# A change to a kernel

A Trainium2 kernel in raw Bass. Each change is traced through the code before it is run; then its result is given, and at the end why.

## The inputs

The reference program's inputs, by name, type and shape:

~~~text
x: float32 [32, 64, 1024]
itok_B_0_15: int32 [32]
itok_B_8_3872: int32 [32]
L0_cond_weights: float32 [16, 64, 64]
L0_ffn_qweight: int32 [1024, 768]
L0_ffn_weight_scale: float32 [1024, 1]
L0_ffn_weight_zero_point: float32 [1024, 1]
L0_ffn_bias: float32 [1024]
L1_cond_log_dt: float32 [64]
L1_cond_C: float32 [64, 64, 2]
L1_cond_log_A_real: float32 [64, 64]
L1_cond_A_imag: float32 [64, 64]
L1_cond_D: float32 [64]
L1_ffn_qweight: int32 [8, 1024, 32]
L1_ffn_lut4: float32 [1024, 16]
L1_ffn_lut8: float32 [1024, 256]
L1_ffn_bias: float32 [1024]
~~~

## The kernel

This version passes the check below. Parts that the changes do not touch are left out, as marked.

~~~python
import math
import concourse.bass as bass
from concourse import mybir
def adaln_ffn_kernel(nc, x, cond_id, length, cond_w, q0, scale0, zero0, bias0,
                     log_dt, cmat, log_a_real, a_imag, dvec, q1, lut4, lut8, bias1, out):
    F32, F32R, BF16 = mybir.dt.float32, mybir.dt.float32r, mybir.dt.bfloat16
    I32, U16, U8 = mybir.dt.int32, mybir.dt.uint16, mybir.dt.uint8
    ALU, ACT = mybir.AluOpType, mybir.ActivationFunctionType
    ds = bass.ds
    B, C, T = x.shape
    NST = a_imag.shape[1]
    P = 128
    ROWS = B * C
    NR = ROWS // P
    KT = T // P
    GRP = q0.shape[1] // 3
    O = T
    NG = O // 8
    BLK = T // P
    GH = 4
    NGH = C // GH
    CG, NCH = 12, 10
    LAST = NG - CG * NCH
    LW = 17
    TILES = NR + 1
    PAD_ID = 2 * ROWS
    THR = float(2.0 ** 12 + 2.0 ** -11)
    MAGIC = 1.5 * 2.0 ** 23
    TAU = 2.0 * math.pi
    kpad = nc.dram_tensor("kpad", [C, P + T], F32).ap()
    x1_dram = nc.dram_tensor("x1_dram", [ROWS, T], F32).ap()
    xc_dram = nc.dram_tensor("xc_dram", [ROWS, T], F32).ap()
    ids_dram = nc.dram_tensor("ids_dram", [TILES * P, 1], I32).ap()
    used = [(nc.sbuf_base + 31) // 32 * 32]
    def region(nbytes):
        at = used[0]
        used[0] += nbytes
        return at
    def at(name, shape, dt, offset):
        return nc.alloc_sbuf_tensor_at(name, shape, dt, offset=offset)
    r_const = region(6 * 1024)
    r_main = region(64 * 1024)
    r_weights = region(32 * 1024)
    r_work = region(41 * 1024)
    r_table = region(62 * 1024)
    assert used[0] <= nc.sbuf_usable_end, (used[0], nc.sbuf_usable_end)
    def packer(start, size):
        pos = [start]
        def put(name, shape, dt):
            n = 1
            for s in shape[1:]:
                n *= s
            n *= {F32: 4, F32R: 4, I32: 4, BF16: 2, U16: 2, U8: 1}[dt]
            n = (n + 31) // 32 * 32
            t = at(name, shape, dt, pos[0])
            pos[0] += n
            assert pos[0] <= start + size, name
            return t
        return put
# ... lines 60 to 63 left out
    before = const("before", [P, P], F32)
# ... lines 65 to 79 left out
    d_sb = const("d_sb", [1, C], F32)
    ids_sb = const("ids_sb", [P, TILES], I32)
    gather_id = const("gather_id", [P, TILES], I32)
    table_off = const("table_off", [1, TILES], I32)
    codes_i = at("codes_i", [P, 8, 4, GRP], I32, r_main)
    codes_b = at("codes_b", [P, 8, 4 * GRP], BF16, r_main + 32 * 1024)
    kt = [at(f"kt{n}", [P, C, 32], F32, r_main + n * 8192) for n in range(8)]
    x1t = at("x1t", [P, C, BLK, B], F32, r_main)
    w1 = at("w1", [P, 2, KT, O], F32, r_main)
    q_t = at("q_t", [P, KT, O], F32R, r_weights)
    toep = at("toep", [P, 8, T], F32, r_weights)
    onehot = [at(f"onehot{h}", [P, CG, 8, 64], BF16, r_weights + h * 12288) for h in range(2)]
    ffn = packer(r_weights, 32 * 1024)
    xg = [ffn(f"xg{u}", [P, T], F32) for u in range(2)]
    x1g = [ffn(f"x1g{u}", [P, T], F32) for u in range(2)]
    xct = [ffn(f"xct{u}", [P, T], F32) for u in range(2)]
    yo = [ffn(f"yo{u}", [P, T], F32) for u in range(2)]
    work = packer(r_work, 41 * 1024)
    raw0 = work("raw0", [P, 8, 3 * GRP], I32)
    nat = [work(f"nat{n}", [C, NST], F32) for n in range(24)]
    nat2 = [work(f"nat2_{n}", [C, 2 * NST], F32) for n in range(4)]
    par = [work(f"par{n}", [P, C], F32) for n in range(4)]
    iota_m = work("iota_m", [P, 32], F32)
    natc = work("natc", [C, NST, 2], F32)
    logs, exps, expo, frac_ = [work(n, [C, NST + 1], F32) for n in ("logs", "exps", "expo", "frac_")]
    expo_i = work("expo_i", [C, NST + 1], I32)
    work = packer(r_work, 41 * 1024)
    yt = [work(f"yt{u}", [P, BLK, GH * B], F32) for u in range(2)]
    xr = [work(f"xr{u}", [P, T], F32) for u in range(2)]
    mask_row = work("mask_row", [P, T], F32)
    bits = work("bits", [P, 4, KT * P], BF16)
    rep_words = work("rep_words", [P, 4, 16 * 32], I32)
    plane_words = work("plane_words", [P, 4, 32], I32)
    code8 = work("code8", [P, KT, NG], U8)
    junk_c = work("junk_c", [P, T], BF16)
    iota_t = yt[0]
    work = packer(r_work, 41 * 1024)
    bd = [work(f"bd{u}", [P, 3, CG, 8 * LW], BF16) for u in range(2)]
    leaf_mask = [work(f"leaf_mask{u}", [P, 4, CG, 8], U8) for u in range(2)]
    bias1_bc = work("bias1_bc", [P, O], F32)
    sm = [work(f"sm{n}", [P, NGH], F32) for n in range(8)]
    sc = [work(f"sc{n}", [P, 1], F32) for n in range(3)]
    si = [work(f"si{n}", [P, 1], I32) for n in range(2)]
    slots = work("slots", [P, NGH], I32)
    rowid = work("rowid", [P, NGH], I32)
    elem_f = work("elem_f", [P, NGH], F32)
# ... lines 126 to 142 left out
    MC = KT * 4 * CG * 8
# ... lines 144 to 149 left out
    ps = nc.alloc_psum_tensor("ps", [P, 8, 512], F32)
    def banks(a, n=2):
        return ps[:, a:a + n, :].rearrange("p a n -> p (a n)")
    def sem(name):
        return nc.alloc_semaphore(name)
# ... lines 155 to 168 left out
    xb_ok = sem("xb_ok")
    h_mm = sem("h_mm")
    h_hi = sem("h_hi")
    h_lo = sem("h_lo")
    main0 = sem("main0")
    x1_ok = sem("x1_ok")
    x1_tr = sem("x1_tr")
    x1t_ok = sem("x1t_ok")
    st_x1 = [sem(f"st_x1{u}") for u in range(2)]
    ld_t = [sem(f"ld_t{u}") for u in range(2)]
    conv_mm = sem("conv_mm")
    yt_ok = sem("yt_ok")
    row_tr = sem("row_tr")
    xr_ok = sem("xr_ok")
    norm_ok = sem("norm_ok")
    st_xc = [sem(f"st_xc{u}") for u in range(2)]
    ld_words = sem("ld_words")
    ld_rep = sem("ld_rep")
    bits_ok = sem("bits_ok")
# ... lines 188 to 200 left out
    bd_ok = sem("bd_ok")
    oh_ok = sem("oh_ok")
    leaves = sem("leaves")
    mask_cp = sem("mask_cp")
    picked = sem("picked")
    w_ok = sem("w_ok")
    ld_b1 = sem("ld_b1")
    gat = [sem(f"gat{u}") for u in range(2)]
    gat1 = [sem(f"gat1{u}") for u in range(2)]
    xc_tr = sem("xc_tr")
    xct_ok = sem("xct_ok")
    res_ok = sem("res_ok")
    main1 = sem("main1")
    yo_ok = sem("yo_ok")
    st_out = [sem(f"st_out{u}") for u in range(2)]
    def pairs(eng, n, step):
        step(0, 0)
        step(1, 1)
        with eng.Fori(1, n // 2 - 1) as i:
            step(2 * i, 0)
            step(2 * i + 1, 1)
        step(n - 2, 0)
        step(n - 1, 1)
    def is_int(v):
        return isinstance(v, int)
    def wait_pos(eng, s, v):
        if not is_int(v) or v > 0:
            eng.wait_ge(s, v)
    def group_rows(dram, g, hh):
        return dram.rearrange("(b c) t -> c b t", c=C)[ds(GH * g + hh, 1), :, :].rearrange("a b t -> (a b) t")
    block = nc.Block()
    with block:
        @block.sync
        def _(sp):
# ... lines 235 to 247 left out
            def load_x(r, u):
                sp.dma_start(xt[u][:], x.rearrange("b c t -> (b c) t")[ds(r * P, P), :]).then_inc(ld_x[u], 16)
                for b2 in range(2):
                    which = sp.value_load(cond_sb[0:1, ds(2 * r + b2, 1)], min_val=0, max_val=cond_w.shape[0] - 1)
                    sp.dma_start(wbd[b2 * C:(b2 + 1) * C, u, b2 * C:(b2 + 1) * C],
                                 cond_w[ds(which, 1), :, :].rearrange("a c d -> (a c) d")).then_inc(ld_w[u], 16)
            sp.wait_ge(ld_small, 16 * (7 + GH))
            sp.wait_ge(consts, 1)
            load_x(0, 0)
# ... lines 257 to 260 left out
            def layer0(r, u):
                if not is_int(r) or r < NR - 2:
                    sp.wait_ge(h_mm, r + 1)
                    sp.wait_ge(xb_ok, r + 1)
                    load_x(r + 2, u)
                sp.wait_ge(x1_ok, r + 1)
                sp.dma_start(x1_dram[ds(r * P, P), :], x1[u][:]).then_inc(st_x1[u], 16)
            pairs(sp, NR, layer0)
            def load_toep(g, u):
                for hh in range(GH):
                    src = kpad[ds(GH * g + hh, 1), :]
                    src = bass.AP(tensor=src.tensor, offset=src.offset, ap=[[1, P], [1, T]])
                    sp.dma_start(toep[:, GH * u + hh, :], src).then_inc(ld_t[u], 16)
            sp.wait_ge(kp_dma, 16)
            sp.wait_ge(kp_zero, 16)
            sp.wait_ge(main0, NR)
            load_toep(0, 0)
            load_toep(1, 1)
            def conv_io(g, u):
                if not is_int(g) or g < NGH - 2:
                    sp.wait_ge(conv_mm, g + 1)
                    load_toep(g + 2, u)
                sp.wait_ge(xr_ok, g + 1)
                for hh in range(GH):
                    sp.dma_start(group_rows(xc_dram, g, hh), xr[u][hh * B:(hh + 1) * B, :]).then_inc(st_xc[u], 16)
            pairs(sp, NGH, conv_io)
            sp.wait_ge(conv_mm, NGH)
            sp.dma_start(lut_nat[:], lut8.rearrange("(a g) c -> g a c", a=8)).then_inc(ld_lut, 16)
            sp.dma_start(lut4_nat[:], lut4.rearrange("(a g) c -> g a c", a=8)).then_inc(ld_lut, 16)
            sp.wait_ge(norm_ok, NGH)
            sp.wait_ge(sel_ok, 8)
            for u in range(2):
                sp.wait_ge(st_xc[u], 16 * GH * NGH // 2)
            sp.dma_start(bias1_bc[:], bass.AP(tensor=bias1.tensor, offset=0, ap=[[0, P], [1, O]])).then_inc(ld_b1, 16)
        @block.gpsimd
        def _(pool):
            g = nc.gpsimd
            def eye(t, base, mult, cmp, fill, src=None):
                g.affine_select(out=t, in_=t, compare_op=cmp, fill=fill, base=base, pattern=[[mult, P]],
                                channel_multiplier=1)
# ... lines 301 to 334 left out
            def layer0(r, u):
                pool.wait_ge(ld_x[u], 8 * (r + 2 - u))
                wait_pos(pool, x1_ok, r - 1)
                g.tensor_tensor(xb[u][:], xt[u][:], bias0_bc[:], ALU.add).then_inc(xb_ok, 1)
            pairs(pool, NR, layer0)
            def load_words(i):
                wait_pos(pool, code_mm, i)
                wait_pos(pool, pack_ok, i)
                pool.dma_start(plane_words[:], q1[4:8, ds(i * P, P), :].rearrange("k g w -> g k w")).then_inc(ld_words, 16)
                for a in range(8):
                    src = q1[0:4, ds(a * P + i * 16, 16), :]
                    src = bass.AP(tensor=src.tensor, offset=src.offset, ap=[[0, 16], [O * 32, 4], [1, 16 * 32]])
                    pool.dma_start(rep_words[16 * a:16 * a + 16, :, :], src).then_inc(ld_rep, 16)
            load_words(0)
            with pool.Fori(1, 8) as i:
# ... lines 350 to 352 left out
            for u in range(2):
                pool.wait_ge(st_xc[u], 16 * GH * NGH // 2)
            for q in range(GH):
                g.iota(rowid[q * B:(q + 1) * B, :], pattern=[[GH, NGH]], base=q, channel_multiplier=C)
# ... lines 357 to 365 left out
            for k in range(NGH):
                pool.indirect_dma_start(ids_dram[:, :], bass.IndirectOffsetOnAxis(ap=slots[:, k:k + 1], axis=0),
                                        rowid[:, k:k + 1], None,
                                        bounds_check=TILES * P - 1, oob_is_err=False).then_inc(ids_sc, 16)
            def block_diag(c, u, n):
                if not is_int(c) or c >= 2:
                    pool.wait_ge(leaves, KT * (c - 1))
                for part in range(3):
                    last = g.tensor_tensor(
                        bd[u][:, part, 0:n, :].rearrange("p k (a l) -> p k a l", a=8),
                        lutc[:, part, ds(CG * c, n), :].unsqueeze(2).to_broadcast([P, n, 8, LW]),
                        own_block[:].unsqueeze(1).unsqueeze(3).to_broadcast([P, n, 8, LW]), ALU.mult)
                last.then_inc(bd_ok, 1)
            pool.wait_ge(lut_ok, 1)
            block_diag(0, 0, CG)
            block_diag(1, 1, CG)
            pool.wait_ge(ids_sc, 16 * NGH)
            pool.dma_start(ids_sb[:], ids_dram.rearrange("(t p) a -> p (t a)", p=P),
                           allow_slow_non_contiguous=True).then_inc(ids_ld, 16)
            with pool.Fori(1, NCH // 2) as i:
                block_diag(2 * i, 0, CG)
                block_diag(2 * i + 1, 1, CG)
            block_diag(NCH, 0, LAST)
            pool.wait_ge(rank, 4)
            pool.wait_ge(leaves, KT * (NCH + 1))
            pool.wait_ge(ld_b1, 16)
            def gather_xc(k, u):
                pool.indirect_dma_start(xg[u][:], None, xc_dram[:, :],
                                        bass.IndirectOffsetOnAxis(ap=gather_id[:, k:k + 1], axis=0),
                                        bounds_check=ROWS - 1, oob_is_err=False).then_inc(gat[u], 16)
            def gather_x1(k, u):
                pool.indirect_dma_start(x1g[u][:], None, x1_dram[:, :],
                                        bass.IndirectOffsetOnAxis(ap=gather_id[:, k:k + 1], axis=0),
                                        bounds_check=ROWS - 1, oob_is_err=False).then_inc(gat1[u], 16)
            for u in range(2):
                pool.wait_ge(st_x1[u], 16 * NR // 2)
            for k in range(2):
                gather_xc(k, k)
                gather_x1(k, k)
            for k in range(TILES):
# ... lines 406 to 409 left out
                pool.wait_ge(gat1[u], 16 * (k // 2 + 1))
                g.tensor_tensor(x1g[u][:], x1g[u][:], bias1_bc[:], ALU.add).then_inc(res_ok, 1)
                pool.wait_ge(yo_ok, k + 1)
                pool.indirect_dma_start(out.rearrange("b c t -> (b c) t"),
                                        bass.IndirectOffsetOnAxis(ap=ids_sb[:, k:k + 1], axis=0),
                                        yo[u][:], None, bounds_check=ROWS - 1, oob_is_err=False).then_inc(st_out[u], 16)
                if k + 2 < TILES:
                    gather_x1(k + 2, u)
            pool.wait_ge(st_out[0], 16 * ((TILES + 1) // 2))
            pool.wait_ge(st_out[1], 16 * (TILES // 2))
        @block.scalar
        def _(act):
# ... lines 422 to 430 left out
            a.activation(codes_b[:].rearrange("p t k -> p (t k)"), codes_i[:].rearrange("p t v k -> p (t v k)"),
                         ACT.Copy, bias=-32.0).then_inc(act_pre, 1)
            with act.Fori(0, 4) as i:
                for u in range(2):
                    act.wait_ge(qt_mm, 2 * i + u + 1)
                    a.activation(q_t[:, :, ds((2 * i + u) * P, P)],
                                 banks(2 * u).rearrange("p (k n) -> p k n", n=P), ACT.Copy).then_inc(qt_ev, 1)
            act.wait_ge(dve_pre, 4)
            a.activation(kt[6][:], kt[0][:], ACT.Exp, scale=32.0)
# ... lines 440 to 443 left out
            act.wait_ge(pe_pre, 2)
            a.activation(kt[0][0:32, :, :], banks(0, 4)[0:32, :].rearrange("p (h m) -> p h m", m=32)[:, :, ::-1], ACT.Copy).then_inc(act_pre, 1)
            def x_sum(r, u):
                act.drain()
                act.wait_ge(ld_x[u], 8 * (r + 2 - u))
                wait_pos(act, h_mm, r - 1)
                a.activation(junk[:], xt[u][:], ACT.Copy, accum_out=xsum[:, u:u + 1]).then_inc(xsum_ok, 1)
            def high_part(r, u):
                act.wait_ge(h_mm, r + 1)
                wait_pos(act, main0, r - 1)
                a.activation(ht[u][0][:].rearrange("p k r -> p (k r)"), banks(0), ACT.Copy).then_inc(h_hi, 1)
            x_sum(0, 0)
            high_part(0, 0)
            def layer0(r, u):
                if not is_int(r) or r < NR - 1:
                    x_sum(r + 1, 1 - u)
                    high_part(r + 1, 1 - u)
            pairs(act, NR, layer0)
            def norms(g, u):
                act.drain()
                act.wait_ge(xr_ok, g + 1)
                a.activation(junk_c[:], xr[u][:], ACT.Square, accum_out=norm_new[:, u:u + 1])
                act.drain()
                a.activation(norm2[:, ds(g, 1)], norm_new[:, u:u + 1], ACT.Copy).then_inc(norm_ok, 1)
            def copy_out(g, u):
                act.wait_ge(conv_mm, g + 1)
                wait_pos(act, row_tr, g - 1)
                for hh in range(GH):
                    last = a.activation(yt[u][:, :, hh * B:(hh + 1) * B],
                                        banks(2 * u)[:, hh * BLK * B:(hh + 1) * BLK * B].rearrange("p (j b) -> p j b", b=B),
                                        ACT.Copy)
                last.then_inc(yt_ok, 1)
                if not is_int(g) or g > 0:
                    norms(g - 1, 1 - u)
            def codes(i):
                act.wait_ge(code_mm, i + 1)
                wait_pos(act, sel_ok, i)
                a.activation(code8[:].rearrange("p t g -> p (t g)"), banks(6), ACT.Copy).then_inc(code_ok, 1)
            copy_out(0, 0)
            copy_out(1, 1)
# ... lines 484 to 490 left out
            a.activation(lut_cols[:, 0:16, :].rearrange("p h (a l) -> p h a l", l=16),
                         lut_nat[:].rearrange("p a (h l) -> p h a l", l=16), ACT.Copy)
            a.activation(lut_cols[:, 16, :], lut4_nat[:].rearrange("p a l -> p (a l)"), ACT.Copy).then_inc(lut_hi, 1)
            act.wait_ge(lut_mm, 1)
            act.wait_ge(x1t_ok, NR)
            for u in range(2):
                act.wait_ge(st_x1[u], 8 * NR)
                act.wait_ge(st_xc[u], 8 * GH * NGH)
            a.activation(lut_rest[:].rearrange("p l g -> p (l g)"), banks(0, 5)[:, 0:LW * NG], ACT.Copy, scale=0.5).then_inc(lut_hi, 1)
            act.wait_ge(lut_hi, 2)
            a.activation(lutc[:, 0, :, :], lut_rest[:].rearrange("p l g -> p g l"), ACT.Copy).then_inc(lut_hi, 1)
            act.wait_ge(lut_ok, 1)
            def unit(c, uc, n):
                for t in range(KT):
                    u = t % 2
                    wait_pos(act, picked, KT * c + t - 1)
                    a.activation(leaf_mask[u][:].rearrange("p l k a -> p (l k a)")[:, 0:4 * n * 8],
                                 sel[:, ds(c * MC + t * 4 * n * 8, 4 * n * 8)], ACT.Copy).then_inc(mask_cp, 1)
                    if not (is_int(c) and c == 0 and t == 0):
                        store(c if t else c - 1, (t - 1) % KT, n if t else CG)
            def store(c, t, n):
                u = t % 2
                act.wait_ge(picked, KT * c + t + 1)
                view = ps[:, 4 * u:4 * u + 4, 0:n // 4 * 8 * LW].rearrange("p a (k o l) -> p a k o l", o=8, l=LW)
                for l, leaf in ((0, 0), (1, 16)):
                    dst = w1[:, l, t, :].rearrange("p (o g) -> p g o", o=8)[:, ds(CG * c, n), :]
                    last = a.activation(dst.rearrange("p (a k) o -> p a k o", a=4), view[:, :, :, :, leaf], ACT.Copy)
                last.then_inc(w_ok, 1)
            unit(0, 0, CG)
            with act.Fori(1, NCH) as c:
                unit(c, 0, CG)
            unit(NCH, 0, LAST)
            store(NCH, KT - 1, LAST)
            def copy_xct(k, u):
                act.wait_ge(xc_tr, k + 1)
                wait_pos(act, main1, k - 1)
                a.activation(xct[u][:], banks(0), ACT.Copy).then_inc(xct_ok, 1)
            copy_xct(0, 0)
            copy_xct(1, 1)
            with act.Fori(1, NR // 2) as i:
                copy_xct(2 * i, 0)
                copy_xct(2 * i + 1, 1)
            copy_xct(TILES - 1, 0)
        @block.tensor
        def _(pe):
            mm = nc.tensor.matmul
            pe.wait_ge(act_pre, 2)
            pe.wait_ge(consts, 2)
            def transpose_codes(n, u):
                wait_pos(pe, qt_ev, n - 1)
                for k in range(KT):
                    last = mm(banks(2 * u)[:, k * P:(k + 1) * P],
                              codes_b[:, ds(n, 1), k * P:(k + 1) * P].rearrange("p a k -> p (a k)"),
                              ident_bf[:], start=True, stop=True)
                last.then_inc(qt_mm, 1)
# ... lines 546 to 558 left out
            def mix(r, u):
                pe.wait_ge(ld_x[u], 8 * (r + 2 - u))
                pe.wait_ge(ld_w[u], 16 * (r + 2 - u))
                pe.wait_ge(xsum_ok, r + 1)
                for k in range(KT):
                    cols = xt[u][:].rearrange("p (g v) -> p v g", v=4)[:, k // 2, (k % 2) * P:(k % 2) * P + P]
                    mm(banks(0)[:, k * P:(k + 1) * P], cols, wbd[:, u, :], start=True, stop=True)
                mm(ps[:, 6, 0:1], wbd[:, u, :], xsum[:, u:u + 1], start=True, stop=True).then_inc(h_mm, 1)
            def layer0(r, u):
                pe.wait_ge(h_lo, r + 1)
                if not is_int(r) or r < NR - 1:
                    wait_pos(pe, x1t_ok, r - 1)
                    mix(r + 1, 1 - u)
                wait_pos(pe, x1_ok, r - 1)
                for half in range(2):
                    for k in range(KT):
                        for part in range(2):
                            last = mm(ps[:, 2 + 2 * u + half, :], ht[u][part][:, k, :],
                                      q_t[:, k, half * 512:(half + 1) * 512],
                                      start=(k == 0 and part == 0), stop=(k == KT - 1 and part == 1))
                last.then_inc(main0, 1)
                if not is_int(r) or r > 0:
                    if not is_int(r) or r < NR - 1:
                        pe.wait_ge(h_lo, r + 2)
                    transpose_x1(r - 1, 1 - u)
            def transpose_x1(r, u):
                pe.wait_ge(x1_ok, r + 1)
                wait_pos(pe, x1t_ok, r)
                for k in range(BLK):
                    last = nc.tensor.transpose(banks(6)[:, k * P:(k + 1) * P], x1[u][:, k * P:(k + 1) * P], ident[:])
                last.then_inc(x1_tr, 1)
            mix(0, 0)
            pairs(pe, NR, layer0)
            transpose_x1(NR - 1, 1)
            pe.wait_ge(x1t_ok, NR)
            def conv(g, u):
                pe.wait_ge(ld_t[u], 32 * (g + 2 - u))
                wait_pos(pe, yt_ok, g - 1)
                for hh in range(GH):
                    o0 = (hh % 2) * BLK * B
                    for d in range(BLK):
                        rhs = x1t[:, ds(GH * g + hh, 1), 0:BLK - d, :].rearrange("p a k b -> p (a k b)")
                        last = mm(ps[:, 2 * u + hh // 2, o0 + d * B:o0 + BLK * B],
                                  toep[:, GH * u + hh, (BLK - 1 - d) * P:(BLK - d) * P], rhs,
                                  start=(d == 0), stop=(d == BLK - 1))
                last.then_inc(conv_mm, 1)
            def to_rows(g, u):
                pe.wait_ge(yt_ok, g + 1)
                wait_pos(pe, xr_ok, g)
                for k in range(BLK):
                    last = nc.tensor.transpose(banks(4)[:, k * P:(k + 1) * P], yt[u][:, k, :], ident[:])
                last.then_inc(row_tr, 1)
            def high_codes(i):
                pe.wait_ge(bits_ok, i + 1)
                wait_pos(pe, code_ok, i)
                for t in range(KT):
                    for k in range(4):
                        last = mm(banks(6)[:, t * NG:(t + 1) * NG], bits[:, k, t * P:(t + 1) * P],
                                  plane_id[:, k, :], start=(k == 0), stop=(k == 3))
                last.then_inc(code_mm, 1)
# ... lines 619 to 630 left out
            pe.wait_ge(yt_ok, NGH)
            pe.wait_ge(xr_ok, NGH)
            for hi in range(LW):
                last = nc.tensor.transpose(banks(0, 5)[:, hi * P:(hi + 1) * P], lut_cols[:, hi, :], ident[:])
# ... lines 635 to 637 left out
            mm(ps[:, 5, 0:NGH], ones[:], sm[1][:], start=False, stop=True)
            mm(ps[:, 5, 32:33], ones[:], sc[0][:], start=True, stop=True).then_inc(rank_mm, 1)
            pe.wait_ge(lut_ok, 1)
            pe.wait_ge(rank, 2)
            pe.wait_ge(code_ok, 8)
            def unit(c, uc, n):
                pe.wait_ge(bd_ok, c + 1)
                for t in range(KT):
                    u, half = t % 2, t // 4
                    if t % 4 == 0:
                        pe.wait_ge(oh_ok, 2 * c + half + 1)
                    wait_pos(pe, w_ok, KT * c + t - 1)
                    for k in range(n):
                        lhs = onehot[half][:, k, 2 * (t % 4):2 * (t % 4) + 2, :].rearrange("p j w -> p (j w)")
                        per = n // 4
                        for part in range(3):
                            last = mm(ps[:, 4 * u + k // per, (k % per) * 8 * LW:(k % per + 1) * 8 * LW], lhs,
                                      bd[uc][:, part, k, :], start=(part == 0), stop=(part == 2))
                    last.then_inc(leaves, 1)
            unit(0, 0, CG)
            unit(1, 1, CG)
            with pe.Fori(1, NCH // 2) as i:
                unit(2 * i, 0, CG)
                unit(2 * i + 1, 1, CG)
            unit(NCH, 0, LAST)
            pe.wait_ge(w_ok, KT * (NCH + 1))
            pe.wait_ge(rank, 4)
            def to_cols(k, u):
                pe.wait_ge(gat[u], 8 * (k + 2 - u))
                wait_pos(pe, xct_ok, k)
                for t in range(KT):
                    last = nc.tensor.transpose(banks(0)[:, t * P:(t + 1) * P], xg[u][:, t * P:(t + 1) * P], ident[:])
                last.then_inc(xc_tr, 1)
            def ffn1(k, u):
                if not (is_int(k) and k == TILES - 1):
                    to_cols(k + 1, 1 - u)
                off = pe.value_load(table_off[0:1, ds(k, 1)], min_val=0, max_val=KT * O)
                pe.wait_ge(xct_ok, k + 1)
                wait_pos(pe, yo_ok, k - 1)
                wv = w1[:].rearrange("p l t o -> p (l t o)")
                for half in range(2):
                    for t in range(KT):
                        last = mm(ps[:, 2 + 2 * u + half, :], xct[u][:, t * P:(t + 1) * P],
                                  wv[:, ds(off + t * O + half * 512, 512)], start=(t == 0), stop=(t == KT - 1))
                last.then_inc(main1, 1)
            to_cols(0, 0)
            ffn1(0, 0)
            ffn1(1, 1)
            with pe.Fori(1, NR // 2) as i:
                ffn1(2 * i, 0)
                ffn1(2 * i + 1, 1)
            ffn1(TILES - 1, 0)
        @block.vector
        def _(dve):
# ... lines 692 to 699 left out
            (lar, aim, ear, adt, wdt, th, ea, em1, fr, fr2, sn, sh, cm1, cs1, zr, zi, nr_, ni_, m2, tmp,
             tmp2, tmp3, csr, csi) = nat
            dve.wait_ge(ld_small, 16 * (7 + GH))
            ts(expo[:], logs[:], 1.0 / math.log(2.0), None, ALU.mult)
            dve.drain()
# ... lines 705 to 722 left out
            dve.drain()
            def fraction(dst, src, times, t):
                ts(dst, src, times, None, ALU.mult)
                dve.drain()
                ts(t, dst, MAGIC, MAGIC, ALU.add, ALU.subtract)
                dve.drain()
                return tt(dst, dst, t, ALU.subtract)
# ... lines 730 to 742 left out
            def combine(dst, p0, q0_, p1, q1_, op):
                tt(tmp[:], p0, q0_, ALU.mult)
                tt(tmp2[:], p1, q1_, ALU.mult)
                dve.drain()
                tt(dst, tmp[:], tmp2[:], op)
                dve.drain()
# ... lines 749 to 770 left out
            def over_m(t):
                return t[:].unsqueeze(2).to_broadcast([P, C, 32])
# ... lines 773 to 776 left out
            def phase(dst, times, shift_lo, shift_hi):
                for lo, sh_ in ((0, shift_lo), (NST, shift_hi)):
                    ts(dst[lo:lo + NST, :, :], kt[1][lo:lo + NST, :, :], times, sh_, ALU.mult, ALU.add)
                dve.drain()
                ts(kt[5][:], dst[:], MAGIC, MAGIC, ALU.add, ALU.subtract)
                dve.drain()
                last = tt(dst[:], dst[:], kt[5][:], ALU.subtract)
                dve.drain()
                return last
# ... lines 786 to 794 left out
            dve.drain()
            tt(kt[5][:, :, ::-1], kt[2][:], kt[6][:], ALU.mult).then_inc(dve_pre, 1)
            dve.wait_ge(consts, 2)
            dve.wait_ge(ld_small, 16 * (7 + GH))
            v.tensor_copy(len_pf[:], len_p[:])
            tt(mask_t[:], mask_t[:].bitcast(I32), len_bc[:].unsqueeze(1).to_broadcast([P, BLK, B]), ALU.is_lt)
# ... lines 801 to 812 left out
            dve.drain()
            def low_part(r, u):
                dve.wait_ge(h_hi, r + 1)
                v.tensor_copy(s_sb[:, u:u + 1], ps[:, 6, 0:1])
                tt(ht[u][1][:].rearrange("p k r -> p (k r)"), banks(0),
                   ht[u][0][:].rearrange("p k r -> p (k r)").bitcast(F32), ALU.subtract).then_inc(h_lo, 1)
            def layer0(r, u):
                if not is_int(r) or r < NR - 1:
                    low_part(r + 1, 1 - u)
                dve.drain()
                dve.wait_ge(main0, r + 1)
                tt(prod[:], banks(2 + 2 * u), scale_bc[:], ALU.mult)
                dve.drain()
                stt(prod[:], nzs_bc[:], s_sb[:, u:u + 1], prod[:], ALU.mult, ALU.add)
                dve.drain()
                dve.wait_ge(xb_ok, r + 1)
                wait_pos(dve, x1_tr, r - 1)
                if not is_int(r) or r >= 2:
                    dve.wait_ge(st_x1[u], 8 * (r - u))
                tt(x1[u][:], prod[:], xb[u][:], ALU.add).then_inc(x1_ok, 1)
                if not is_int(r) or r > 0:
                    store_x1t(r - 1)
            def store_x1t(r):
                dve.wait_ge(x1_tr, r + 1)
                for b2 in range(2):
                    dst = x1t[:, :, :, ds(2 * r + b2, 1)].rearrange("p h k a -> p k (h a)")
                    src = banks(6).rearrange("p (k b h) -> p k b h", b=2, h=C)[:, :, b2, :]
                    last = tt(dst, src, mask_t[:, :, ds(2 * r + b2, 1)].to_broadcast([P, BLK, C]), ALU.mult)
                last.then_inc(x1t_ok, 1)
            low_part(0, 0)
            pairs(dve, NR, layer0)
            store_x1t(NR - 1)
            def rows(g, u):
                dve.drain()
                dve.wait_ge(row_tr, g + 1)
                wait_pos(dve, norm_ok, g - 1)
                if not is_int(g) or g >= 2:
                    dve.wait_ge(st_xc[u], 32 * (g - u))
                tt(xr[u][:].rearrange("p (j k w) -> p k w j", k=BLK, j=16),
                   banks(4).rearrange("p (k t) -> p k t", t=P)[:, :, ::-1].rearrange("p k (w j) -> p k w j", j=16),
                   mask_row[:].rearrange("p (k w j) -> p k w j", k=BLK, j=16), ALU.mult).then_inc(xr_ok, 1)
            def unpack(dst, src):
                for j in range(16):
                    if j < 15:
                        last = ts(dst(j), src, 14 - j, 0x4000, ALU.logical_shift_left, ALU.bitwise_and)
                    else:
                        last = ts(dst(j), src, 1, 0x4000, ALU.logical_shift_right, ALU.bitwise_and)
                return last
            def plane_bits(i):
                dve.wait_ge(ld_words, 16 * (i + 1))
                wait_pos(dve, code_mm, i)
                bv = bits[:].bitcast(U16).rearrange("p k (j w) -> p k j w", j=16)
                unpack(lambda j: bv[:, :, j, :], plane_words[:].bitcast(U16)).then_inc(bits_ok, 1)
            def pack_onehot(i):
                dve.wait_ge(ld_rep, 128 * (i + 1))
                dst = packed[:, ds(i * 512, 512)]
                ts(dst, rep_words[:, 0, :], code_mask[:, 0:1], None, ALU.bitwise_xor)
                for k in range(1, 4):
                    dve.drain()
                    last = stt(dst, rep_words[:, k, :], code_mask[:, k:k + 1], dst, ALU.bitwise_xor, ALU.bitwise_and)
                last.then_inc(pack_ok, 1)
            def select_masks(i):
                dve.wait_ge(code_ok, i + 1)
                main = sel[:, 0:NCH * MC].rearrange("p (c t l k o) -> p c t l k o", t=KT, l=4, k=CG, o=8)
                tail = sel[:, NCH * MC:NCH * MC + KT * 4 * LAST * 8].rearrange("p (t l k o) -> p t l k o", t=KT, l=4, k=LAST)
                for l in range(4):
                    ts(main[:, :, :, l, :, ds(i, 1)].rearrange("p c t k a -> p t c (k a)"),
                       code8[:, :, 0:NCH * CG].rearrange("p t (c k) -> p t c k", k=CG), 8 >> l, None, ALU.bitwise_and)
                    last = ts(tail[:, :, l, :, ds(i, 1)].rearrange("p t k a -> p t (k a)"),
                              code8[:, :, NCH * CG:], 8 >> l, None, ALU.bitwise_and)
                last.then_inc(sel_ok, 1)
            for u in range(2):
                dve.wait_ge(st_x1[u], 8 * NR)
            plane_bits(0)
            pack_onehot(0)
            rows(0, 0)
            select_masks(0)
            def two_groups(i):
                plane_bits(i)
                pack_onehot(i)
                rows(2 * i - 1, 1)
                rows(2 * i, 0)
                select_masks(i)
# ... lines 896 to 908 left out
            for u in range(2):
                dve.wait_ge(st_xc[u], 16 * GH * NGH // 2)
            dve.wait_ge(consts, 4)
            use8, ahead, t0, t1_, slot_l, pos, dif, _ = sm
# ... lines 913 to 923 left out
            assert cur is ahead
            tt(sc[0][:], ahead[:, NGH - 1:], use8[:, NGH - 1:], ALU.add).then_inc(rank, 1)
            dve.wait_ge(rank_mm, 1)
            v.tensor_copy(pos[:], ps[:, 5, 0:NGH])
            ts(si[0][:], ps[:, 5, 32:33], float(P - 1), None, ALU.add).then_inc(rank, 1)
            dve.drain()
            ts(si[1][:], si[0][:], 7, 7, ALU.logical_shift_right, ALU.logical_shift_left)
# ... lines 931 to 939 left out
            dve.drain()
            tt(slots[:], dif[:], slot_l[:], ALU.add).then_inc(rank, 1)
            ts(table_off[:], tile_at[:], sc[1][0:1, :], float(KT * O), ALU.is_ge, ALU.mult)
            def one_hot(c, half, n):
                wait_pos(dve, leaves, KT * (c - 1) + 4 * half + 4)
                src = packed[:].bitcast(U16).rearrange("p (g w) -> p g w", w=64)[:, ds(CG * c, n), :]
                dst = onehot[half][:].bitcast(U16)
                for jj in range(8):
                    j = 8 * half + jj
                    o = dst[:, 0:n, jj, :]
                    if j < 15:
                        last = ts(o, src, 14 - j, 0x4000, ALU.logical_shift_left, ALU.bitwise_and)
                    else:
                        last = ts(o, src, 1, 0x4000, ALU.logical_shift_right, ALU.bitwise_and)
                last.then_inc(oh_ok, 1)
            def pick(c, t, n):
                u, per = t % 2, n // 4
                dve.wait_ge(leaves, KT * c + t + 1)
                dve.wait_ge(mask_cp, KT * c + t + 1)
                v.memset(gate[:], 0.0)
# ... lines 960 to 967 left out
                last.then_inc(picked, 1)
            def chunk(c, n, n_next):
                for t in range(KT):
                    pick(c, t, n)
                    if t % 4 == 3 and n_next:
                        one_hot(c + 1, t // 4, n_next)
            one_hot(0, 0, CG)
            one_hot(0, 1, CG)
            with dve.Fori(0, NCH - 1) as c:
                chunk(c, CG, CG)
            chunk(NCH - 1, CG, LAST)
            dve.wait_ge(ids_ld, 16)
            ts(gather_id[:], ids_sb[:], float(ROWS - 1), None, ALU.min).then_inc(rank, 1)
            chunk(NCH, LAST, 0)
            def result(k, u):
                dve.wait_ge(main1, k + 1)
                dve.wait_ge(res_ok, k + 1)
                if not is_int(k) or k >= 2:
                    dve.wait_ge(st_out[u], 8 * (k - u))
                tt(yo[u][:], banks(2 + 2 * u), x1g[u][:], ALU.add).then_inc(yo_ok, 1)
            result(0, 0)
            result(1, 1)
            with dve.Fori(1, NR // 2) as i:
                result(2 * i, 0)
                result(2 * i + 1, 1)
            result(TILES - 1, 0)
_INS = ['x', 'itok_B_0_15', 'itok_B_8_3872', 'L0_cond_weights', 'L0_ffn_qweight', 'L0_ffn_weight_scale',
        'L0_ffn_weight_zero_point', 'L0_ffn_bias', 'L1_cond_log_dt', 'L1_cond_C', 'L1_cond_log_A_real',
        'L1_cond_A_imag', 'L1_cond_D', 'L1_ffn_qweight', 'L1_ffn_lut4', 'L1_ffn_lut8', 'L1_ffn_bias']
_OUTS = [((32, 64, 1024), 'float32')]
def kernel(**inputs):
    import numpy as _np
    import concourse.bacc as _bacc
    from concourse import mybir as _mybir
# ... lines 1002 to 1004 left out
    for name in _INS:
        a = _np.ascontiguousarray(inputs[name])
        arrays[f"in_{name}_dram"] = a
        args.append(nc.dram_tensor(f"in_{name}_dram", a.shape, _mybir.dt.from_np(a.dtype), kind="ExternalInput").ap())
    for i, (shape, dtype) in enumerate(_OUTS):
        dt = _mybir.dt.from_np(_np.dtype(dtype))
        args.append(nc.dram_tensor(f"out_{i}_dram", shape, dt, kind="ExternalOutput").ap())
# ... lines 1012 to 1015 left out
~~~

## The check

Each version is built for the chip and then run in the instruction-level simulator with its race detector on. The run must end, and the outputs must be finite and agree with the reference within bounds. A version can fail by a data race, a semaphore race, a deadlock, NaN or inf, wrong values, a read of memory that it has not written, or a refusal by the build. The simulator fills memory that was never written with NaN and refuses most reads of bytes that still belong to an earlier tile.

## Change 1, to the kernel above

~~~diff
--- before.py
+++ after.py
@@ -86,14 +86,16 @@
     kt = [at(f"kt{n}", [P, C, 32], F32, r_main + n * 8192) for n in range(8)]
     x1t = at("x1t", [P, C, BLK, B], F32, r_main)
     w1 = at("w1", [P, 2, KT, O], F32, r_main)
+    w_lo = at("w_lo", [P, 2, KT, O], F32R, r_main)
+    w_hi = at("w_hi", [P, 2, KT, O], F32R, r_table + 62 * 1024 - 64 * 1024)
     q_t = at("q_t", [P, KT, O], F32R, r_weights)
     toep = at("toep", [P, 8, T], F32, r_weights)
     onehot = [at(f"onehot{h}", [P, CG, 8, 64], BF16, r_weights + h * 12288) for h in range(2)]
     ffn = packer(r_weights, 32 * 1024)
+    x_hi = [ffn(f"x_hi{u}", [P, T], F32R) for u in range(2)]
+    x_lo = [ffn(f"x_lo{u}", [P, T], F32R) for u in range(2)]
+    yo = [ffn(f"yo{u}", [P, T], F32) for u in range(2)]
     xg = [ffn(f"xg{u}", [P, T], F32) for u in range(2)]
-    x1g = [ffn(f"x1g{u}", [P, T], F32) for u in range(2)]
-    xct = [ffn(f"xct{u}", [P, T], F32) for u in range(2)]
-    yo = [ffn(f"yo{u}", [P, T], F32) for u in range(2)]
     work = packer(r_work, 41 * 1024)
     raw0 = work("raw0", [P, 8, 3 * GRP], I32)
     nat = [work(f"nat{n}", [C, NST], F32) for n in range(24)]
@@ -113,7 +115,8 @@
     code8 = work("code8", [P, KT, NG], U8)
     junk_c = work("junk_c", [P, T], BF16)
     iota_t = yt[0]
-    work = packer(r_work, 41 * 1024)
+    work = packer(r_work, 39 * 1024)
+    x1g = [work(f"x1g{u}", [P, T], F32) for u in range(2)]
     bd = [work(f"bd{u}", [P, 3, CG, 8 * LW], BF16) for u in range(2)]
     leaf_mask = [work(f"leaf_mask{u}", [P, 4, CG, 8], U8) for u in range(2)]
     bias1_bc = work("bias1_bc", [P, O], F32)
@@ -207,8 +210,11 @@
     ld_b1 = sem("ld_b1")
     gat = [sem(f"gat{u}") for u in range(2)]
     gat1 = [sem(f"gat1{u}") for u in range(2)]
+    w_hi_ok = sem("w_hi_ok")
+    w_lo_ok = sem("w_lo_ok")
     xc_tr = sem("xc_tr")
-    xct_ok = sem("xct_ok")
+    x_hi_ok = sem("x_hi_ok")
+    x_lo_ok = sem("x_lo_ok")
     res_ok = sem("res_ok")
     main1 = sem("main1")
     yo_ok = sem("yo_ok")
@@ -268,6 +274,8 @@
             pairs(sp, NR, layer0)
             def load_toep(g, u):
                 for hh in range(GH):
+                    if not is_int(g) or g >= 2:
+                        sp.wait_ge(conv_mm, GH * (g - 2) + hh + 1)
                     src = kpad[ds(GH * g + hh, 1), :]
                     src = bass.AP(tensor=src.tensor, offset=src.offset, ap=[[1, P], [1, T]])
                     sp.dma_start(toep[:, GH * u + hh, :], src).then_inc(ld_t[u], 16)
@@ -276,15 +284,10 @@
             sp.wait_ge(main0, NR)
             load_toep(0, 0)
             load_toep(1, 1)
-            def conv_io(g, u):
-                if not is_int(g) or g < NGH - 2:
-                    sp.wait_ge(conv_mm, g + 1)
-                    load_toep(g + 2, u)
-                sp.wait_ge(xr_ok, g + 1)
-                for hh in range(GH):
-                    sp.dma_start(group_rows(xc_dram, g, hh), xr[u][hh * B:(hh + 1) * B, :]).then_inc(st_xc[u], 16)
-            pairs(sp, NGH, conv_io)
-            sp.wait_ge(conv_mm, NGH)
+            with sp.Fori(1, NGH // 2) as i:
+                load_toep(2 * i, 0)
+                load_toep(2 * i + 1, 1)
+            sp.wait_ge(conv_mm, C)
             sp.dma_start(lut_nat[:], lut8.rearrange("(a g) c -> g a c", a=8)).then_inc(ld_lut, 16)
             sp.dma_start(lut4_nat[:], lut4.rearrange("(a g) c -> g a c", a=8)).then_inc(ld_lut, 16)
             sp.wait_ge(norm_ok, NGH)
@@ -387,7 +390,6 @@
                 block_diag(2 * i + 1, 1, CG)
             block_diag(NCH, 0, LAST)
             pool.wait_ge(rank, 4)
-            pool.wait_ge(leaves, KT * (NCH + 1))
             pool.wait_ge(ld_b1, 16)
             def gather_xc(k, u):
                 pool.indirect_dma_start(xg[u][:], None, xc_dram[:, :],
@@ -462,11 +464,13 @@
             def norms(g, u):
                 act.drain()
                 act.wait_ge(xr_ok, g + 1)
+                for hh in range(GH):
+                    act.dma_start(group_rows(xc_dram, g, hh), xr[u][hh * B:(hh + 1) * B, :]).then_inc(st_xc[u], 16)
                 a.activation(junk_c[:], xr[u][:], ACT.Square, accum_out=norm_new[:, u:u + 1])
                 act.drain()
                 a.activation(norm2[:, ds(g, 1)], norm_new[:, u:u + 1], ACT.Copy).then_inc(norm_ok, 1)
             def copy_out(g, u):
-                act.wait_ge(conv_mm, g + 1)
+                act.wait_ge(conv_mm, GH * (g + 1))
                 wait_pos(act, row_tr, g - 1)
                 for hh in range(GH):
                     last = a.activation(yt[u][:, :, hh * B:(hh + 1) * B],
@@ -520,17 +524,20 @@
             with act.Fori(1, NCH) as c:
                 unit(c, 0, CG)
             unit(NCH, 0, LAST)
-            store(NCH, KT - 1, LAST)
-            def copy_xct(k, u):
+            def x_high(k, u):
                 act.wait_ge(xc_tr, k + 1)
                 wait_pos(act, main1, k - 1)
-                a.activation(xct[u][:], banks(0), ACT.Copy).then_inc(xct_ok, 1)
-            copy_xct(0, 0)
-            copy_xct(1, 1)
+                a.activation(x_hi[u][:], banks(0), ACT.Copy).then_inc(x_hi_ok, 1)
+            x_high(0, 0)
+            store(NCH, KT - 1, LAST)
+            act.drain()
+            for t in range(KT):
+                a.activation(w_hi[:, :, t, :], w1[:, :, t, :], ACT.Copy).then_inc(w_hi_ok, 1)
+            x_high(1, 1)
             with act.Fori(1, NR // 2) as i:
-                copy_xct(2 * i, 0)
-                copy_xct(2 * i + 1, 1)
-            copy_xct(TILES - 1, 0)
+                x_high(2 * i, 0)
+                x_high(2 * i + 1, 1)
+            x_high(TILES - 1, 0)
         @block.tensor
         def _(pe):
             mm = nc.tensor.matmul
@@ -576,11 +583,11 @@
                             last = mm(ps[:, 2 + 2 * u + half, :], ht[u][part][:, k, :],
                                       q_t[:, k, half * 512:(half + 1) * 512],
                                       start=(k == 0 and part == 0), stop=(k == KT - 1 and part == 1))
+                    if half == 0 and (not is_int(r) or r > 0):
+                        if not is_int(r) or r < NR - 1:
+                            pe.wait_ge(h_lo, r + 2)
+                        transpose_x1(r - 1, 1 - u)
                 last.then_inc(main0, 1)
-                if not is_int(r) or r > 0:
-                    if not is_int(r) or r < NR - 1:
-                        pe.wait_ge(h_lo, r + 2)
-                    transpose_x1(r - 1, 1 - u)
             def transpose_x1(r, u):
                 pe.wait_ge(x1_ok, r + 1)
                 wait_pos(pe, x1t_ok, r)
@@ -592,16 +599,16 @@
             transpose_x1(NR - 1, 1)
             pe.wait_ge(x1t_ok, NR)
             def conv(g, u):
-                pe.wait_ge(ld_t[u], 32 * (g + 2 - u))
                 wait_pos(pe, yt_ok, g - 1)
                 for hh in range(GH):
+                    pe.wait_ge(ld_t[u], 8 * (GH * (g - u) + 2 * hh + 2))
                     o0 = (hh % 2) * BLK * B
                     for d in range(BLK):
                         rhs = x1t[:, ds(GH * g + hh, 1), 0:BLK - d, :].rearrange("p a k b -> p (a k b)")
                         last = mm(ps[:, 2 * u + hh // 2, o0 + d * B:o0 + BLK * B],
                                   toep[:, GH * u + hh, (BLK - 1 - d) * P:(BLK - d) * P], rhs,
                                   start=(d == 0), stop=(d == BLK - 1))
-                last.then_inc(conv_mm, 1)
+                    last.then_inc(conv_mm, 1)
             def to_rows(g, u):
                 pe.wait_ge(yt_ok, g + 1)
                 wait_pos(pe, xr_ok, g)
@@ -660,11 +667,11 @@
                 unit(2 * i, 0, CG)
                 unit(2 * i + 1, 1, CG)
             unit(NCH, 0, LAST)
-            pe.wait_ge(w_ok, KT * (NCH + 1))
+            pe.wait_ge(w_ok, KT * (NCH + 1) - 1)
             pe.wait_ge(rank, 4)
             def to_cols(k, u):
                 pe.wait_ge(gat[u], 8 * (k + 2 - u))
-                wait_pos(pe, xct_ok, k)
+                wait_pos(pe, x_lo_ok, k)
                 for t in range(KT):
                     last = nc.tensor.transpose(banks(0)[:, t * P:(t + 1) * P], xg[u][:, t * P:(t + 1) * P], ident[:])
                 last.then_inc(xc_tr, 1)
@@ -672,13 +679,18 @@
                 if not (is_int(k) and k == TILES - 1):
                     to_cols(k + 1, 1 - u)
                 off = pe.value_load(table_off[0:1, ds(k, 1)], min_val=0, max_val=KT * O)
-                pe.wait_ge(xct_ok, k + 1)
+                pe.wait_ge(x_lo_ok, k + 1)
                 wait_pos(pe, yo_ok, k - 1)
-                wv = w1[:].rearrange("p l t o -> p (l t o)")
-                for half in range(2):
-                    for t in range(KT):
-                        last = mm(ps[:, 2 + 2 * u + half, :], xct[u][:, t * P:(t + 1) * P],
-                                  wv[:, ds(off + t * O + half * 512, 512)], start=(t == 0), stop=(t == KT - 1))
+                hi = w_hi[:].rearrange("p l t o -> p (l t o)")
+                lo = w_lo[:].rearrange("p l t o -> p (l t o)")
+                for t in range(KT):
+                    if is_int(k) and k == 0:
+                        pe.wait_ge(w_lo_ok, t + 1)
+                    xh, xl = x_hi[u][:, t * P:(t + 1) * P], x_lo[u][:, t * P:(t + 1) * P]
+                    for n, (xv, wv) in enumerate(((xh, hi), (xh, lo), (xl, hi))):
+                        for half in range(2):
+                            last = mm(ps[:, 2 + 2 * u + half, :], xv, wv[:, ds(off + t * O + half * 512, 512)],
+                                      start=(t == 0 and n == 0), stop=(t == KT - 1 and n == 2))
                 last.then_inc(main1, 1)
             to_cols(0, 0)
             ffn1(0, 0)
@@ -819,6 +831,8 @@
             def layer0(r, u):
                 if not is_int(r) or r < NR - 1:
                     low_part(r + 1, 1 - u)
+                if not is_int(r) or r > 0:
+                    store_x1t(r - 1)
                 dve.drain()
                 dve.wait_ge(main0, r + 1)
                 tt(prod[:], banks(2 + 2 * u), scale_bc[:], ALU.mult)
@@ -830,8 +844,6 @@
                 if not is_int(r) or r >= 2:
                     dve.wait_ge(st_x1[u], 8 * (r - u))
                 tt(x1[u][:], prod[:], xb[u][:], ALU.add).then_inc(x1_ok, 1)
-                if not is_int(r) or r > 0:
-                    store_x1t(r - 1)
             def store_x1t(r):
                 dve.wait_ge(x1_tr, r + 1)
                 for b2 in range(2):
@@ -975,20 +987,32 @@
             one_hot(0, 1, CG)
             with dve.Fori(0, NCH - 1) as c:
                 chunk(c, CG, CG)
-            chunk(NCH - 1, CG, LAST)
             dve.wait_ge(ids_ld, 16)
             ts(gather_id[:], ids_sb[:], float(ROWS - 1), None, ALU.min).then_inc(rank, 1)
+            chunk(NCH - 1, CG, LAST)
             chunk(NCH, LAST, 0)
+            def x_low(k, u):
+                dve.wait_ge(x_hi_ok, k + 1)
+                wait_pos(dve, main1, k - 1)
+                tt(x_lo[u][:], banks(0), x_hi[u][:].bitcast(F32), ALU.subtract).then_inc(x_lo_ok, 1)
             def result(k, u):
                 dve.wait_ge(main1, k + 1)
                 dve.wait_ge(res_ok, k + 1)
                 if not is_int(k) or k >= 2:
                     dve.wait_ge(st_out[u], 8 * (k - u))
                 tt(yo[u][:], banks(2 + 2 * u), x1g[u][:], ALU.add).then_inc(yo_ok, 1)
+            x_low(0, 0)
+            for t in range(KT):
+                dve.wait_ge(w_hi_ok, t + 1)
+                tt(w_lo[:, :, t, :], w1[:, :, t, :], w_hi[:, :, t, :].bitcast(F32), ALU.subtract).then_inc(w_lo_ok, 1)
+            x_low(1, 1)
             result(0, 0)
+            x_low(2, 0)
             result(1, 1)
             with dve.Fori(1, NR // 2) as i:
+                x_low(2 * i + 1, 1)
                 result(2 * i, 0)
+                x_low(2 * i + 2, 0)
                 result(2 * i + 1, 1)
             result(TILES - 1, 0)
 _INS = ['x', 'itok_B_0_15', 'itok_B_8_3872', 'L0_cond_weights', 'L0_ffn_qweight', 'L0_ffn_weight_scale',
~~~

### Trace

1. The hunks in order.
- Buffers: `w_lo` F32R on `w1`'s bytes at r_main. `w_hi` F32R 64 KiB from r_table − 2 KiB. `x_hi`, `x_lo`, `yo`, `xg` in r_weights. `x1g` to r_work start, work limit 39 KiB.
- Semaphores `w_hi_ok`, `w_lo_ok`, `x_hi_ok`, `x_lo_ok`; `xct_ok` goes.
- SP: `load_toep` waits on `conv_mm` per head; `conv_io` goes; wait `conv_mm` C.
- Pool: the final `leaves` wait goes.
- ACT: `norms` issues the xc stores; `copy_out` waits GH*(g+1); `x_high` and the `w_hi` copies.
- PE: `transpose_x1` between halves; `conv` waits `ld_t` and increments `conv_mm` per head; `w_ok` wait 87; three-product `ffn1`.
- DVE: `store_x1t` earlier; `gather_id` earlier; `x_low` and the `w_lo` loop.

2. Layout in r_weights. `onehot` is 12*8*64*2 = 12288 bytes each, ending at 24576. `x_hi` takes 0 to 8K, `x_lo` 8K to 16K, `yo` 16K to 24K, `xg` 24K to 32K. Does the early gather into `xg` hit a live `onehot`? No, since 24576 is exactly `xg0`'s start. Whether an unprinted buffer (`gate`, for one) sits there is left out.

3. Layout in r_work. `x1g` takes 0 to 8192, the old `yt`. `bd` is 3*12*136*2 = 9792 each, 8192 to 27776. `leaf_mask` runs to 28544, `bias1_bc` to 32640, then `sm` (512), `sc`, `si`, `slots`, `rowid`, `elem_f` to about 33504. The 39 KiB limit is 39936, and `w_hi` starts there. Later allocations are left out, so the total cannot be formed.

4. New overlays in r_work. `bd` covers `xr`, `mask_row` and `bits`. Pool waits for all `st_xc`, and `lut_ok` follows the PE lut transposes, which follow `high_codes`. `bias1_bc` covers `rep_words`: SP waits `sel_ok, 8`, and DVE issues `select_masks(7)` after `pack_onehot(7)`. `rowid` also lies in `rep_words`: the final `st_xc` needs `rows(15)`, after `pack_onehot(7)`. `x1g` over `yt`: `rank` 4 comes from DVE after it waited on every `row_tr`. These close.

5. Layer 0. For r=1: PE does `mix(2)`, half 0, waits `h_lo` 3, then `transpose_x1(0)`, which needs `x1_ok` 1. DVE in `layer0(1)` does `low_part(2)`, giving `h_lo` 3, then `store_x1t(0)` waits `x1_tr` 1, then `main0` 2. Is there a cycle? `x1_ok` 1 comes from DVE's `layer0(0)`, so no. At r=15 the `h_lo` wait is skipped and `x1_ok` 15 exists. Bank 6 holds both mix's column and the transposes; `h_lo` r+2 covers the column's reader, and `x1t_ok` r-1 covers the transpose's reader before `mix(r+1)`. `last` in `layer0` is not altered by the helper, which has its own. Closed.

6. The `conv_mm` counts. Head hh of group g makes 4g+hh+1. `load_toep(2,0)` head 0 waits 4*0+0+1 = 1, head 3 waits 4; `load_toep(15,1)` head 3 waits 4*13+4 = 56. `copy_out(g)` waits 4(g+1), and the end is 64 = C. The slot `GH*u+hh` is free when rewritten. Closed for overwriting.

7. The arrival side of conv. `load_toep` issues four DMAs, each `.then_inc(ld_t[u], 16)`, with nothing between them for g=0 and 1. PE now waits `ld_t[u], 8 * (GH * (g - u) + 2 * hh + 2)`: for g=0 that is 16, 32, 48, 64. Before, the one wait was 64, the sum of all in flight. Does 16 mean that head 0 has landed? The Trainium skill (DMA: Bandwidth & Descriptors) states that each of up to 16 engines posts its own +1, that completion is not FIFO per issuing engine, and that with two DMAs in flight on one semaphore a wait for 16·(k+1) can pass before DMA k has landed. Here four are in flight. Engine 0 may post for heads 0 and 1 while engine 15 has posted nothing, so 16 can be reached with head 0's partitions of engine 15 stale.

8. Does another wait order it? The PE waits before `conv(0)` are `x1t_ok` and `wait_pos(yt_ok, -1)`, which is none. SP waits on no completion between heads. Middle trip g=2: the base of 64 is complete, the waits are 80, 96, 112, 128, and heads 0 to 3 are issued once `conv_mm` reaches 1, 2, 3, 4, with no wait on the previous load. All four can again be in flight. Last trip g=15: waits 464 to 512, same shape. Only the fourth wait of each group is safe.

9. Could other printed waits show that partial sums are tolerated? `ld_w` gets two DMAs of 16 per load and is awaited at 32 multiples; `ld_rep` at 128 per round; `st_xc` at 64 multiples per parity; `ld_x[u]` has one DMA per count, the next issued after `h_mm`. None of them stops at a part of a burst in flight, so the new wait is alone in this.

10. ACT stores. `norms(g)` waits `xr_ok` g+1, then issues four DMAs of `xr[u]`. `rows` for g≥2 waits `st_xc[u]` 32*(g-u): for g=2, 64, the whole of group 0. `norm_ok` covers the ACT read. The issue is from ACT, a legal HWDGE queue. Closed.

11. FFN start. `to_cols(0)` waits `w_ok` 87 = store(10,6), so banks 0 to 3 are free, while `pick` and `store` for t=7 use banks 4 to 7. `x_high(0,0)` writes over `onehot[0]` after `xc_tr` 1, behind all PE leaf matmuls. `store(10,7)`, `drain`, then `w_hi`. Are the bytes under it free? `sel` is read by ACT earlier; `picked` 88 implies leaves, `bd_ok`, and so the Pool reads of `lutc`; `packed` is read by DVE before its last picks. Closed for printed names.

12. `w_lo` in place: DVE waits `w_hi_ok` t+1, so ACT has read that slice of `w1`. PE at k=0 waits `w_lo_ok` t+1. F32R matmul operands are written under F32R names, as `ht` and `q_t` are. `ffn1(1)` uses banks 4 and 5, freed by store(10,7), which precedes `w_hi_ok`.

13. FFN cycle. `to_cols(k+1)` needs `x_lo_ok` k+1. DVE order: x_low 0, w_lo, x_low 1, result 0, x_low 2, result 1. `x_low(2)` needs `x_hi_ok` 3, from `xc_tr` 3 in `ffn1(1)`, which needs `x_lo_ok` 2. No cycle; i=7 gives `x_low(16)`, the last tile. The `rank` count still reaches 4, and the ids load is issued by Pool before its loop.

14. Weighing. Layout, deadlock and FFN ordering close on the printed lines. The per-head `ld_t` wait does not: increments of different unordered DMAs can meet it from the first conv group on. A race detector would be expected to report this as a semaphore race before any value is compared; a data race on `toep` is the same fault seen from memory. The remaining chance of passing rests on a checker that treats one queue's DMAs as ordered.

Verdict before the run: it fails with a semaphore race (chance of passing: 13 in 100).

### Result

The version failed with a semaphore race.

~~~text
SemaphoreRace: PE (I-2351) waits for semaphore $126 ld_t0 >= 16, which can be met by SP (I-479) (incremented it to 16) and also by SP (I-482) (incremented it to 64): on hardware the wait may pass after either.
~~~

## Trying a fix

Steps 7 and 8 found this fault. PE I-2351 is `conv(0, 0)`'s first wait, `ld_t0` ($126) at 16. By their counts, SP I-479 is head 0's load and I-482, reaching 64, head 3's. Each `toep` slot needs its own count, which keeps the per-head start.

~~~diff
--- before.py
+++ after.py
@@ -179,5 +179,5 @@
     x1t_ok = sem("x1t_ok")
     st_x1 = [sem(f"st_x1{u}") for u in range(2)]
-    ld_t = [sem(f"ld_t{u}") for u in range(2)]
+    ld_t = [sem(f"ld_t{s}") for s in range(2 * GH)]
     conv_mm = sem("conv_mm")
     yt_ok = sem("yt_ok")
@@ -279,5 +279,5 @@
                     src = kpad[ds(GH * g + hh, 1), :]
                     src = bass.AP(tensor=src.tensor, offset=src.offset, ap=[[1, P], [1, T]])
-                    sp.dma_start(toep[:, GH * u + hh, :], src).then_inc(ld_t[u], 16)
+                    sp.dma_start(toep[:, GH * u + hh, :], src).then_inc(ld_t[GH * u + hh], 16)
             sp.wait_ge(kp_dma, 16)
             sp.wait_ge(kp_zero, 16)
@@ -602,5 +602,5 @@
                 wait_pos(pe, yt_ok, g - 1)
                 for hh in range(GH):
-                    pe.wait_ge(ld_t[u], 8 * (GH * (g - u) + 2 * hh + 2))
+                    pe.wait_ge(ld_t[GH * u + hh], 8 * (g + 2 - u))
                     o0 = (hh % 2) * BLK * B
                     for d in range(BLK):
~~~

Each slot's semaphore gets 16 per visit, and PE waits for 16, 32 up to 128. The slot's next load is issued after that head's `conv_mm`, hence after the wait, so no two loads share an open count. Six more semaphores should fit. The risk is a second fault, hidden so far, in the FFN overlays: `w_hi` or the early `xg` gather may meet an unprinted buffer. Steps 9 to 13 found none on printed lines. Chance of passing: 77 in 100.

The patched version passed the check.

The pass confirms the fault named by the check and finds no second one; the overlays that the forecast feared are clean in the simulator, though the patched version was not run on a chip. The patch cures the fault. It keeps the head-by-head start and refill of `toep` and gives up nothing but six semaphores. The forecast's word on an unprinted buffer was a guess at left-out lines, marked as a risk.

## Why change 1 failed

The deciding rule comes from the Trainium skill's DMA page: engines post their +1 independently, so DMAs in flight on one semaphore can fill each other's count. Before the change PE waited once per group for the whole sum, and SP issued the next load of that parity only after `sp.wait_ge(conv_mm, g + 1)`.

By that page, which reports stale partitions on trn2 from this pattern, a chip could multiply by stale `toep` bytes. This kernel was not run on one.

The trace in hindsight. The trace's verdict was right, and by the real cause. Step 7 decided it.

Step 8 is false in "Only the fourth wait of each group is safe." After head 0 of `conv(0)`, `conv_mm` is 1, so `load_toep(2, 0)` may issue its head 0 and add to `ld_t[0]` before PE passes the wait for 64. That increment is ordered neither after the wait nor after the loads of heads 1 to 3. Fourth waits are safe only for g=14 and g=15, where no later load of that parity exists. Its "The base of 64 is complete" falls with it. Step 6's "The slot `GH*u+hh` is free when rewritten" holds for PE's reads only: head 0's wait can pass before head 0's load has landed, so the refill that `conv_mm` releases can meet that load still writing the same slot.

Steps 2, 3 and 11 rested partly on left-out allocations. The patched version keeps those layouts and passes, which settles them for the check.

To carry over. When one wait for a batch of DMAs is split into a wait per DMA, check every increment that a wait does not count: it must be ordered after that wait, or after all the increments that the wait counts. Check later refills released by the earlier pieces too. A semaphore per slot, with each refill issued only after the slot's wait, is one way to get this.
